# A change to a kernel

A Trainium2 kernel in Tile. Each change is traced through the code before it is run; then its result is given, and at the end why.

## The inputs

From the reference program:

~~~python
kernel_name = 'mk_adj_resnorm_d2_adj_1024_38a92d'
def setup_inputs(seed: int = 0):
    np.random.seed(seed)
    _w = jnp.asarray
    def _rec_inputs():
        import jax
        import jax.numpy as jnp
        _gk = jax.random.key(seed)
        x = -0.0003929 + 0.9999 * jax.random.normal(jax.random.fold_in(_gk, 1), (32, 512, 1024), jnp.float32)
        _w = (1.0 + jnp.arange(512, dtype=jnp.float32)) ** -0.5
        _w = _w / _w.mean()
        _pij = jnp.clip(0.0625 * _w[:, None] * _w[None, :], 0.0, 1.0)
        _a = jax.random.uniform(jax.random.fold_in(_gk, 2), (512, 512)) < _pij
        _a = jnp.logical_or(_a, jnp.swapaxes(_a, -1, -2))
        _a = jnp.logical_or(_a, jnp.eye(512, dtype=bool))
        _af = _a.astype(jnp.float32)
        _af = _af * jax.random.uniform(jax.random.fold_in(_gk, 3), (512, 512), jnp.float32, 0.05, 0.198159)
        adj = _af
        return x, adj
    x, adj = _rec_inputs()
    def _L0_gnn_setup():
        import jax, jax.numpy as jnp
        import numpy as np
        NEG_SLOPE = 0.01
        key = jax.random.key(seed)
        k1, k2, k3, k4, k5 = jax.random.split(key, 5)
        B, C, N, O = (32, 512, 1024, 512)
        x = jax.random.normal(k1, (B, C, N), dtype=jnp.float32)
        wq = jax.random.normal(k2, (C,), dtype=jnp.float32) * (1.0 / np.sqrt(C))
        wk = jax.random.normal(k3, (C,), dtype=jnp.float32) * (1.0 / np.sqrt(C))
        wm = jax.random.normal(k4, (O, C), dtype=jnp.float32) * (1.0 / np.sqrt(C))
        bm = jax.random.normal(k5, (O,), dtype=jnp.float32) * 0.01
        return {'x': x, 'wq': wq, 'wk': wk, 'wm': wm, 'bm': bm}
    _L0_gnn_all = _L0_gnn_setup()
    _L0_gnn_in = {k: v for k, v in _L0_gnn_all.items() if k in ('wq', 'wk', 'bm', )}
    del _L0_gnn_all
    def _L1_gnn_setup():
        import jax, jax.numpy as jnp
        import numpy as np
        DIM = 199
        K_HOP = 3
        def _khop_support(n, k):
            A = np.eye(n, dtype=np.float64)
            idx = np.arange(n)
            A[idx, (idx + 1) % n] = 1.0
            A[(idx + 1) % n, idx] = 1.0
            S = np.linalg.matrix_power(A, k)
            return (S > 0).astype(np.float32)
        key = jax.random.key(seed)
        kx, kk = jax.random.split(key)
        batch, n, f = (256, DIM, 1024)
        x = jax.random.normal(kx, (batch, n, f), dtype=jnp.float32)
        support = jnp.asarray(_khop_support(n, K_HOP))
        limit = float(np.sqrt(6.0 / (n + n)))
        kernel = jax.random.uniform(kk, (n, n), minval=-limit, maxval=limit, dtype=jnp.float32)
        bias = jnp.zeros((f,), dtype=jnp.float32)
        return {'x': x, 'support': support, 'kernel': kernel, 'bias': bias}
    _L1_gnn_all = _L1_gnn_setup()
    _L1_gnn_in = {k: v for k, v in _L1_gnn_all.items() if k in ('bias', )}
    del _L1_gnn_all
    return {
        "x": x,
        "adj": adj,
        "L0_gnn_wq": _L0_gnn_in["wq"],
        "L0_gnn_wk": _L0_gnn_in["wk"],
        "L0_gnn_bm": _L0_gnn_in["bm"],
        "L1_gnn_bias": _L1_gnn_in["bias"],
    }
~~~

## The kernel

This version passes the check below.

~~~python
from contextlib import ExitStack
import concourse.bass as bass
import concourse.tile as tile
from concourse import mybir
from concourse.masks import make_identity
from concourse._compat import with_exitstack
F32 = mybir.dt.float32
BF16 = mybir.dt.bfloat16
I8 = mybir.dt.int8
U32 = mybir.dt.uint32
AF = mybir.ActivationFunctionType
ALU = mybir.AluOpType
AX = mybir.AxisListType
NEG_SLOPE = 0.01
EPS = 1e-5
TINY = 2.0**-126
FAR = -1e30
@with_exitstack
def gat_gcn_resnorm_kernel(
    ctx: ExitStack,
    tc: tile.TileContext,
    x: bass.AP,
    adj: bass.AP,
    wq: bass.AP,
    wk: bass.AP,
    bm: bass.AP,
    bias: bass.AP,
    out: bass.AP,
):
    nc = tc.nc
    P = 128
    B, C, N = x.shape
    CT = C // P
    NT = N // P
    H = 512
    NH = N // H
    CE = C // 2 + 1
    ZW = C + 2
    G = P // 2
    RH = 60
    R = 2 * RH
    NB = N // R + 1
    LAST = N - (NB - 1) * R
    TL = 48
    NS = 2 * ((NB - 1) * RH + TL)
    const = ctx.enter_context(tc.tile_pool(name="const", bufs=1))
    xpool = ctx.enter_context(tc.tile_pool(name="xpool", bufs=12))
    tpool = ctx.enter_context(tc.tile_pool(name="tpool", bufs=2))
    gpool = ctx.enter_context(tc.tile_pool(name="gpool", bufs=1))
    ypool = ctx.enter_context(tc.tile_pool(name="ypool", bufs=4))
    vpool = ctx.enter_context(tc.tile_pool(name="vpool", bufs=4))
    junk = ctx.enter_context(tc.tile_pool(name="junk", bufs=1))
    small = ctx.enter_context(tc.tile_pool(name="small", bufs=3))
    ps_mm = ctx.enter_context(tc.tile_pool(name="ps_mm", bufs=3, space=bass.MemoryType.PSUM))
    ps_t = ctx.enter_context(tc.tile_pool(name="ps_t", bufs=1, space=bass.MemoryType.PSUM))
    dram = ctx.enter_context(tc.tile_pool(name="dram", bufs=1, space=bass.MemoryType.DRAM))
    ident = const.tile([P, P], F32, name="ident")
    make_identity(nc, ident)
    mhalf = const.tile([P, 1], F32, name="mhalf")
    nc.vector.memset(mhalf, -0.5)
    adj_sb = const.tile([P, CT, C], F32, name="adj_sb")
    nc.sync.dma_start(out=adj_sb, in_=adj.rearrange("(r p) c -> p r c", p=P))
    wq_sb = const.tile([P, CT], F32, name="wq_sb")
    nc.scalar.dma_start(out=wq_sb, in_=wq.rearrange("(t p) -> p t", p=P))
    wk_sb = const.tile([P, CT], F32, name="wk_sb")
    nc.scalar.dma_start(out=wk_sb, in_=wk.rearrange("(t p) -> p t", p=P))
    bm_sb = const.tile([P, CT], F32, name="bm_sb")
    nc.scalar.dma_start(out=bm_sb, in_=bm.rearrange("(t p) -> p t", p=P))
    bias_bc = const.tile([P, N], F32, name="bias_bc")
    nc.scalar.dma_start(out=bias_bc, in_=bias.partition_broadcast(P))
    tri = const.tile([P, 2, G], F32, name="tri")
    nc.vector.memset(tri, 1.0)
    for half in range(2):
        p0 = half * G
        nc.gpsimd.affine_select(
            out=tri[p0 : p0 + G, 0, :], in_=tri[p0 : p0 + G, 0, :], pattern=[[-2, G]],
            compare_op=ALU.is_ge, fill=0.0, base=half * RH, channel_multiplier=1,
        )
        nc.gpsimd.affine_select(
            out=tri[p0 : p0 + G, 1, :], in_=tri[p0 : p0 + G, 1, :], pattern=[[2, G]],
            compare_op=ALU.is_ge, fill=0.0, base=-2 - half * RH, channel_multiplier=-1,
        )
    nc.vector.memset(tri[:, :, 0:1], 1.0)
    for row, i in ((0, 0), (G, 1)):
        nc.vector.memset(tri[row : row + 1, i, :], 1.0)
        nc.vector.memset(tri[row : row + 1, 1 - i, :], 0.0)
    el = const.tile([P, 2], F32, name="el")
    nc.vector.memset(el[:, 0:1], 1.0)
    nc.vector.memset(el[:, 1:2], NEG_SLOPE)
    nc.vector.memset(el[0:1, :], 0.0)
    nc.vector.memset(el[G : G + 1, :], 0.0)
    nel = const.tile([P, 2], F32, name="nel")
    nc.vector.tensor_scalar(nel, el, -1.0, None, ALU.mult)
    first = const.tile([P, 2 * N - P], BF16, name="first")
    nc.vector.memset(first, TINY)
    nc.gpsimd.affine_select(
        out=first, in_=first, pattern=[[-1, 2 * N - P]], compare_op=ALU.is_ge,
        fill=0.0, base=N - P - 1, channel_multiplier=1,
    )
    zrow = const.tile([P, NT, ZW], F32, name="zrow")
    zs = const.tile([P, NB, ZW], F32, name="zs")
    nc.vector.memset(zs, 0.0)
    nc.vector.memset(zs[:, :, 0:1], FAR)
    nc.vector.memset(zs[:, :, C + 1 : ZW], 1.0)
    for row in (0, G):
        nc.vector.memset(zs[row : row + 1, :, C + 1 : ZW], 0.0)
    xs = {}
    def load(b, ct):
        xt = xpool.tile([P, N], F32, name=f"x_{b}_{ct}", tag="x")
        nc.sync.dma_start(out=xt, in_=x[b, ct * P : (ct + 1) * P, :])
        xs.setdefault(b, []).append(xt)
    for b in range(3):
        for ct in range(CT):
            load(b, ct)
    tdb = [dram.tile([3 * NS, ZW], F32, name=f"td{i}", tag=f"td{i}") for i in range(2)]
    for td in tdb:
        nc.sync.dma_start(
            out=td.rearrange("(s u) c -> s u c", u=3)[N:NS, 0, :], in_=zs[P + N - NS : P, 0, :]
        )
        odd = td.rearrange("(s w u) c -> s w (u c)", w=2, u=3)
        for r in range(0, NS // 2, P):
            n = min(P, NS // 2 - r)
            nc.sync.dma_start(
                out=odd[r : r + n, 1, ZW : 3 * ZW],
                in_=zs[0:n, 0:2, :].rearrange("p j c -> p (j c)"),
            )
    wmT = const.tile([P, CT, ZW], F32, name="wmT")
    for ct in range(CT):
        pt = ps_mm.tile([P, C], F32, name=f"pt_{ct}", tag="mm")
        for ot in range(CT):
            nc.tensor.transpose(
                pt[:, ot * P : (ot + 1) * P], adj_sb[:, ot, ct * P : (ct + 1) * P], ident
            )
        if ct % 2:
            nc.scalar.copy(wmT[:, ct, 1 : C + 1], pt)
        else:
            nc.vector.tensor_copy(wmT[:, ct, 1 : C + 1], pt)
    nc.vector.tensor_copy(wmT[:, :, 0], wq_sb)
    nc.vector.tensor_copy(wmT[:, :, C + 1], wk_sb)
    w1 = adj_sb
    nc.vector.tensor_tensor(w1, adj_sb, adj_sb, ALU.mult)
    for ct in range(CT):
        nc.vector.tensor_tensor(
            w1[:, ct, ct * P : (ct + 1) * P], w1[:, ct, ct * P : (ct + 1) * P], ident, ALU.add
        )
    info = {}
    ys = {}
    vs = {}
    ranks = {}
    due = {}
    gs = {}
    us = {}
    ops = {}
    zps = {}
    tabs = {}
    tds = {}
    mixes = {}
    bws = {}
    def project(b, nt, part):
        xb = xs[b]
        if part == 0:
            zps[b, nt] = ps_mm.tile([P, 2, H], F32, name=f"zp_{b}_{nt}", tag="mm")
        zp = zps[b, nt]
        for ct in range(part * CT // 2, (part + 1) * CT // 2):
            for h in range(2):
                nc.tensor.matmul(
                    zp[:, h, 0:CE],
                    xb[ct][:, nt * P : (nt + 1) * P],
                    wmT[:, ct, h * CE : (h + 1) * CE],
                    start=(ct == 0),
                    stop=(ct == CT - 1),
                )
        if part == 1:
            nc.scalar.copy(
                zrow[:, nt, :].rearrange("p (h c) -> p h c", h=2), zps.pop((b, nt))[:, :, 0:CE]
            )
    def spread(b):
        qb = ps_mm.tile([P, N], F32, name=f"qb_{b}", tag="mm")
        for nt in range(NT):
            nc.tensor.transpose(
                qb[:, nt * P : (nt + 1) * P], zrow[:, nt, 0:1].to_broadcast([P, P]), ident
            )
        qs = junk.tile([P, N], F32, name=f"qs_{b}", tag="qs")
        nc.scalar.copy(qs, qb)
        kc = small.tile([P, NT], F32, name=f"kc_{b}", tag="kc")
        nc.vector.tensor_copy(kc, zrow[:, :, C + 1])
        nc.vector.memset(zrow[:, :, C + 1], 1.0)
        td = tdb[b % 2]
        rank = small.tile([P, NT], F32, name=f"rank_{b}", tag="rank")
        ranki = small.tile([P, NT], U32, name=f"ranki_{b}", tag="ranki")
        sgn = small.tile([P, NT], F32, name=f"sgn_{b}", tag="sgn")
        qmax = small.tile([P, 1], F32, name=f"qmax_{b}", tag="qmax")
        bw = small.tile([P, 2], F32, name=f"bw_{b}", tag="bw")
        ranks[b] = (rank, ranki)
        tds[b] = td
        bws[b] = bw
        info[b] = (qs, kc, sgn, qmax)
    def place(b, nt):
        rank, ranki = ranks[b]
        qs = info[b][0]
        o = N - P - nt * P
        lt = junk.tile([P, N], I8, name=f"lt_{b}_{nt}", tag="lt")
        nc.vector.scalar_tensor_tensor(
            lt, qs, zrow[:, nt, 0:1], first[:, o : o + N],
            ALU.subtract, ALU.is_lt, accum_out=rank[:, nt : nt + 1],
        )
        nc.vector.tensor_scalar(ranki[:, nt : nt + 1], rank[:, nt : nt + 1], 3.0, None, ALU.mult)
    def send(b, nt):
        td, ranki = tds[b], ranks[b][1]
        sc = nc.gpsimd.indirect_dma_start(
            out=td[:, :],
            out_offset=bass.IndirectOffsetOnAxis(ap=ranki[:, nt : nt + 1], axis=0),
            in_=zrow[:, nt, :],
            in_offset=None,
            bounds_check=3 * N - 3,
            oob_is_err=False,
        )
        tc.declare_no_dep(sc.ins, group=f"sc_{b}", reason="ranks are distinct")
        tc.add_to_no_dep_group(f"sc_{b}", sc.ins)
    def order(b, nt):
        place(b, nt)
        send(b, nt)
    def top(b):
        qs, kc, sgn, qmax = info[b]
        nc.vector.tensor_reduce(qmax, qs, AX.X, ALU.max)
        nc.vector.tensor_scalar(bws[b], nel, qmax, None, ALU.mult)
    def count(b, nt):
        qs, kc, sgn, qmax = info[b]
        sg = junk.tile([P, N], I8, name=f"sg_{b}_{nt}", tag="sg")
        nc.scalar.activation(
            sg, qs, AF.Sign, bias=kc[:, nt : nt + 1], accum_out=sgn[:, nt : nt + 1]
        )
    def share(b):
        qs, kc, sgn, qmax = info[b]
        half = small.tile([P, NT], U32, name=f"half_{b}", tag="half")
        nc.vector.tensor_scalar(half, sgn, -0.25, 0.25 * N - 0.25, ALU.mult, ALU.add)
        idx = small.tile([P, NT], U32, name=f"idx_{b}", tag="idx")
        nc.vector.tensor_scalar(idx, half, 2.0, None, ALU.mult)
        t = small.tile([P, 2, NT], F32, name=f"tk_{b}", tag="tk")
        nc.vector.tensor_scalar(t[:, 0, :], kc, qmax, 0.0, ALU.add, ALU.min)
        nc.vector.tensor_scalar(t[:, 1, :], kc, qmax, 0.0, ALU.add, ALU.max)
        tl = small.tile([P, NT], F32, name=f"tl_{b}", tag="tl")
        nc.vector.scalar_tensor_tensor(tl, t[:, 0, :], NEG_SLOPE, t[:, 1, :], ALU.mult, ALU.add)
        ac = small.tile([P, NT, 3], F32, name=f"ac_{b}", tag="ac")
        nc.scalar.activation(ac[:, :, 1], t[:, 0, :], AF.Exp, scale=1.0 - NEG_SLOPE)
        nc.scalar.activation(ac[:, :, 2], t[:, 1, :], AF.Exp, scale=NEG_SLOPE - 1.0)
        info[b] = (idx, ac, kc, tl)
    def fetch(b):
        zd = tds[b].rearrange("(s u) c -> s u c", u=3)
        full = zd[0 : (NB - 1) * R, 0, :].rearrange("(j q p) c -> q p j c", q=2, p=RH)
        for half in range(2):
            r = (NB - 1) * R + half * RH
            n = min(RH, N - r)
            nc.sync.dma_start(
                out=zs[half * G + 1 : half * G + 1 + n, NB - 1, :], in_=zd[r : r + n, 0, :]
            )
        for j0, j1 in ((0, 2), (NB - 2, NB - 1), (2, NB - 2)):
            for half in range(2):
                nc.sync.dma_start(
                    out=zs[half * G + 1 : half * G + 1 + RH, j0:j1, :],
                    in_=full[half, :, j0:j1, :],
                )
    def weigh(b, part):
        bw = bws[b]
        if part == 0:
            w = small.tile([P, 2, NB], F32, name=f"w_{b}", tag="w")
            lt = junk.tile([P, 2, NB, G], F32, name=f"lw_{b}", tag="lw")
            tabs[b] = (lt, w)
        lt, w = tabs[b]
        some = ((NB - 2, NB), (0, 2)) if part == 0 else ((0, NB - 2), (2, NB))
        for i, (j0, j1) in enumerate(some):
            nc.scalar.activation(
                w[:, i, j0:j1], zs[:, j0:j1, 0], AF.Exp,
                bias=bw[:, i : i + 1], scale=el[:, i : i + 1],
            )
        for i, (j0, j1) in enumerate(some):
            nc.vector.tensor_tensor(
                lt[:, i, j0:j1],
                tri[:, i, :].unsqueeze(1).to_broadcast([P, j1 - j0, G]),
                w[:, i, j0:j1].unsqueeze(2).to_broadcast([P, j1 - j0, G]),
                ALU.mult,
            )
    def table(b, step):
        lt, td = tabs[b][0], tds[b].rearrange("(s w u) c -> s w u c", w=2, u=3)
        tp = ps_t.tile([P, 2, H], F32, name=f"tp_{b}_{step}", tag="t")
        js = (NB - 1 - step, step)
        for h in range(2):
            for i, j in enumerate(js):
                nc.tensor.matmul(
                    tp[i * G : (i + 1) * G, h, 0:CE], lt[:, i, j, :],
                    zs[:, j, h * CE : (h + 1) * CE], start=True, stop=True,
                )
        ts = tpool.tile([P, ZW], F32, name=f"ts_{b}_{step}", tag="ts")
        nc.scalar.copy(ts.rearrange("p (h c) -> p h c", h=2), tp[:, :, 0:CE])
        for i, j in enumerate(js):
            to = j - 1 + 2 * i
            if 0 <= to < NB and i == 0:
                nc.gpsimd.tensor_copy(zs[0:1, to, 1:ZW], ts[0:1, 1:ZW])
            elif 0 <= to < NB:
                nc.scalar.copy(zs[G : G + 1, to, 1:ZW], ts[G : G + 1, 1:ZW])
        for i, j in enumerate(js):
            n = RH if j < NB - 1 else TL
            nc.sync.dma_start(
                out=td[j * RH : j * RH + n, 0, 1 + i, :], in_=ts[i * G + 1 : i * G + 1 + n, :]
            )
    def pick(b, mt):
        idx = info[b][0]
        if mt == 0:
            gs[b] = gpool.tile([P, NT, 3 * ZW], F32, name=f"g_{b}", tag="g")
        nc.gpsimd.indirect_dma_start(
            out=gs[b][:, mt, :],
            out_offset=None,
            in_=tds[b].rearrange("(s u) c -> s (u c)", u=3),
            in_offset=bass.IndirectOffsetOnAxis(ap=idx[:, mt : mt + 1], axis=0),
            bounds_check=N,
            oob_is_err=False,
        )
    def shares(b, k0=0, k1=NT):
        idx, ac, kc, tl = info[b]
        if k0 == 0:
            g = gs.pop(b).rearrange("p k (u c) -> p k u c", u=3)
            ra = small.tile([P, NT, 3], F32, name=f"ra_{b}", tag="ra")
            mixes[b] = (g, ra)
        g, ra = mixes[b]
        n, ks = k1 - k0, slice(k0, k1)
        t = small.tile([P, NT], F32, name=f"s_{b}_{k0}", tag="s")[:, 0:n]
        den = small.tile([P, NT], F32, name=f"den_{b}_{k0}", tag="den")[:, 0:n]
        nc.vector.tensor_tensor(t, g[:, ks, 0, 0], kc[:, ks], ALU.add)
        nc.vector.scalar_tensor_tensor(t, t, NEG_SLOPE, t, ALU.mult, ALU.max)
        nc.vector.tensor_tensor(t, t, tl[:, ks], ALU.subtract)
        nc.scalar.activation(ac[:, ks, 0], t, AF.Exp)
        nc.vector.tensor_tensor(ra[:, ks], g[:, ks, :, C + 1], ac[:, ks], ALU.mult)
        nc.vector.tensor_reduce(den, ra[:, ks], AX.X, ALU.add)
        nc.vector.reciprocal(den, den)
        nc.vector.tensor_tensor(
            ra[:, ks], ac[:, ks], den.unsqueeze(2).to_broadcast([P, n, 3]), ALU.mult
        )
    def scale(b, some):
        g, ra = mixes[b]
        for k in some:
            u = g[:, k, 1, 1 : C + 1]
            nc.scalar.activation(u, u, AF.Copy, scale=ra[:, k, 1:2])
    def gain(b, some):
        g, ra = mixes[b]
        for k in some:
            u = g[:, k, 1, 1 : C + 1]
            for i in (2, 0):
                nc.vector.scalar_tensor_tensor(
                    u, g[:, k, i, 1 : C + 1], ra[:, k, i : i + 1], u, ALU.mult, ALU.add
                )
            us.setdefault(b, []).append(u)
    def stats(key, t):
        who = "_".join(str(i) for i in key)
        st = small.tile([P, NH, 6], F32, name=f"st_{who}", tag="st")
        for h in range(NH):
            nc.vector.bn_stats(st[:, h, :], t[:, h * H : (h + 1) * H])
        mv = small.tile([P, 2], F32, name=f"mv_{who}", tag="mv")
        nc.vector.bn_aggr(mv, st)
        due[key] = [t, mv]
    def root(*key):
        mv = due[key][1]
        rs = small.tile([P, 1], F32, name="rs_" + "_".join(str(i) for i in key), tag="rs")
        nc.gpsimd.tensor_scalar(rs, mv[:, 1:2], EPS, None, ALU.add)
        nc.gpsimd.tensor_tensor(rs, rs, mhalf, ALU.pow)
        due[key].append(rs)
    def shift(*key):
        t, mv, rs = due[key]
        nb = small.tile([P, 1], F32, name="nb_" + "_".join(str(i) for i in key), tag="nb")
        nc.vector.scalar_tensor_tensor(nb, mv[:, 0:1], -1.0, rs, ALU.mult, ALU.mult)
        due[key].append(nb)
    def apply(*key):
        t, mv, rs, nb = due.pop(key)
        nc.scalar.activation(t, t, AF.Identity, bias=nb, scale=rs)
    def turn(b, ot):
        ub = us[b]
        op = ps_mm.tile([P, N], F32, name=f"op_{b}_{ot}", tag="mm")
        for mt in range(NT):
            nc.tensor.transpose(
                op[:, mt * P : (mt + 1) * P], ub[mt][:, ot * P : (ot + 1) * P], ident
            )
        t = ypool.tile([P, N], F32, name=f"y_{b}_{ot}", tag="y")
        nc.scalar.activation(t, op, AF.Relu, bias=bm_sb[:, ot : ot + 1])
        ys.setdefault(b, []).append(t)
    def join(b, ot):
        if ot > 0:
            shift(0, b, ot - 1)
        t = ys[b][ot]
        nc.vector.tensor_tensor(t, t, xs[b][ot], ALU.add)
        stats((0, b, ot), t)
        if ot > 0:
            apply(0, b, ot - 1)
    def layer1(b, mt, h):
        yt = ys[b]
        if h == 0:
            ops[b, mt] = ps_mm.tile([P, N], F32, name=f"o1_{b}_{mt}", tag="mm")
        op = ops[b, mt]
        for ct in range(CT):
            nc.tensor.matmul(
                op[:, h * H : (h + 1) * H],
                w1[:, ct, mt * P : (mt + 1) * P],
                yt[ct][:, h * H : (h + 1) * H],
                start=(ct == 0),
                stop=(ct == CT - 1),
            )
    def layer1g(b, mts, ct):
        yt = ys[b]
        for mt in mts:
            if ct == 0:
                ops[b, mt] = ps_mm.tile([P, N], F32, name=f"o1_{b}_{mt}", tag="mm")
            for h in range(NH):
                nc.tensor.matmul(
                    ops[b, mt][:, h * H : (h + 1) * H],
                    w1[:, ct, mt * P : (mt + 1) * P],
                    yt[ct][:, h * H : (h + 1) * H],
                    start=(ct == 0),
                    stop=(ct == CT - 1),
                )
    def stats1(b, mt):
        t = vpool.tile([P, N], F32, name=f"v_{b}_{mt}", tag="v")
        nc.vector.tensor_tensor(t, ops.pop((b, mt)), bias_bc, ALU.add)
        stats((1, b, mt), t)
        vs[b, mt] = t
    def store(b, mt):
        nc.sync.dma_start(out=out[b, mt * P : (mt + 1) * P, :], in_=vs.pop((b, mt)))
    def last(b, mt):
        op = ops.pop((b, mt))
        t = vpool.tile([P, N], F32, name=f"v_{b}_{mt}", tag="v")
        st = small.tile([P, NH, 6], F32, name=f"st_1_{b}_{mt}", tag="st")
        mv = small.tile([P, 2], F32, name=f"mv_1_{b}_{mt}", tag="mv")
        halves = [slice(h * H, (h + 1) * H) for h in range(NH)]
        for h, some in enumerate(halves):
            nc.vector.tensor_tensor(t[:, some], op[:, some], bias_bc[:, some], ALU.add)
            nc.vector.bn_stats(st[:, h, :], t[:, some])
            if h == 0:
                shift(1, b, mt - 1)
                apply(1, b, mt - 1)
                store(b, mt - 1)
        nc.vector.bn_aggr(mv, st)
        due[1, b, mt] = [t, mv]
        root(1, b, mt)
        shift(1, b, mt)
        t, mv, rs, nb = due.pop((1, b, mt))
        nc.scalar.activation(t[:, halves[0]], t[:, halves[0]], AF.Identity, bias=nb, scale=rs)
        nc.vector.tensor_scalar(
            t[:, halves[1]], t[:, halves[1]], rs, nb, ALU.mult, ALU.add
        )
        for some in halves:
            nc.sync.dma_start(out=out[b, mt * P : (mt + 1) * P, some], in_=t[:, some])
    def begin():
        for z in range(NT):
            project(0, z, 0)
            project(0, z, 1)
        spread(0)
        for nt in range(NT):
            order(0, nt)
        top(0)
        fetch(0)
        for z in range(NT):
            project(1, z, 0)
            project(1, z, 1)
            count(0, z)
        share(0)
        weigh(0, 0)
        weigh(0, 1)
        spread(1)
        for z in range(NT):
            project(2, z, 0)
            if 2 * z < NB:
                table(0, 2 * z)
            if z < NT // 2:
                order(1, 2 * z)
            project(2, z, 1)
            if 2 * z + 1 < NB:
                table(0, 2 * z + 1)
            if z < NT // 2:
                order(1, 2 * z + 1)
            if z == NT // 2:
                for mt in range(NT):
                    pick(0, mt)
                top(1)
                fetch(1)
            if z >= NT // 2:
                for nt in range(3 * z - 12, min(3 * z - 9, NT)):
                    count(1, nt)
        spread(2)
        share(1)
    def opening():
        place(2, 0)
        weigh(1, 0)
        place(2, 1)
        place(2, 2)
        table(1, 0)
        table(1, 1)
        weigh(1, 1)
        shares(0, 0, NT // 2)
        for k in range(NT // 2):
            scale(0, [k])
            gain(0, [k])
            if k % 2:
                table(1, 2 + k // 2)
        shares(0, NT // 2, NT)
        for k in range(NT // 2, NT):
            scale(0, [k])
            gain(0, [k])
            if k % 2:
                table(1, 2 + k // 2)
        for nt in range(3):
            send(2, nt)
        for ot in range(CT):
            turn(0, ot)
            if ot < NB - 6:
                table(1, 6 + ot)
            join(0, ot)
            root(0, 0, ot)
            load(3, ot)
        shift(0, 0, CT - 1)
        apply(0, 0, CT - 1)
        for mt in range(NT):
            pick(1, mt)
        for nt in range(3, NT):
            place(2, nt)
            send(2, nt)
        for nt in range(NT):
            count(2, nt)
        top(2)
        fetch(2)
        for ct in range(CT):
            layer1g(0, range(CT - 1), ct)
        for mt in range(CT - 1):
            stats1(0, mt)
            root(1, 0, mt)
        for ct in range(CT):
            layer1g(0, (CT - 1,), ct)
        shift(1, 0, 0)
        apply(1, 0, 0)
    def slot(s):
        new, mid, old = s + 2, s + 1, s - 1
        tz = NT // 2
        for z in range(NT):
            step = 2 * (z - tz)
            project(new, z, 0)
            if z == 0:
                stats1(old, CT - 1)
                shares(s)
                shift(1, old, 1)
                shift(1, old, 2)
                scale(s, range(NT // 2))
            if step >= 0:
                table(mid, step)
            if z == 6:
                root(0, s, 1)
                turn(s, 2)
            project(new, z, 1)
            if z == 0:
                root(1, old, CT - 1)
                apply(1, old, 1)
                gain(s, range(2))
                store(old, 0)
                store(old, 1)
            if z == 1:
                gain(s, range(2, NT // 2))
                scale(s, range(NT // 2, NT))
                apply(1, old, 2)
                store(old, 2)
            if z == 2:
                shift(1, old, CT - 1)
                weigh(mid, 0)
                weigh(mid, 1)
                gain(s, range(NT // 2, 6))
                apply(1, old, CT - 1)
                store(old, CT - 1)
            if z == 3:
                gain(s, range(6, NT))
                share(mid)
            if z == 5:
                root(0, s, 0)
            if z in (4, 5):
                turn(s, z - 4)
            if z == 6:
                turn(s, 3)
            if step >= 0:
                table(mid, step + 1)
            if z in (4, 5):
                join(s, z - 4)
            if z == 6:
                join(s, 2)
                root(0, s, 2)
                join(s, 3)
                root(0, s, 3)
            if z == 7:
                shift(0, s, CT - 1)
                apply(0, s, CT - 1)
            if new + 1 < B and z in (5, 6):
                load(new + 1, z - 5)
        table(mid, NB - 1)
        spread(new)
        if new + 1 < B:
            for ct in (2, 3):
                load(new + 1, ct)
        for h in range(CT * NH):
            layer1(s, h // NH, h % NH)
            if h < 3:
                for nt in range(3 * h, min(3 * h + 3, NT)):
                    order(new, nt)
                    count(new, nt)
            if h == 2:
                stats1(s, 0)
                root(1, s, 0)
                top(new)
            if h == 3:
                for mt in range(NT):
                    pick(mid, mt)
                fetch(new)
            if h == 4:
                stats1(s, 1)
                root(1, s, 1)
                shift(1, s, 0)
                apply(1, s, 0)
            if h == 6:
                stats1(s, 2)
                root(1, s, 2)
            if h == 6 and new == B - 1:
                weigh(new, 0)
                weigh(new, 1)
                table(new, 0)
    def end():
        s, mid, old = B - 2, B - 1, B - 3
        table(mid, 1)
        stats1(old, CT - 1)
        root(1, old, CT - 1)
        shares(s, 0, NT // 2)
        for k in range(NT // 2):
            scale(s, [k])
            gain(s, [k])
            if k % 2:
                table(mid, 2 + k // 2)
        shares(s, NT // 2, NT)
        for k in range(NT // 2, NT):
            scale(s, [k])
            gain(s, [k])
            if k % 2:
                table(mid, 2 + k // 2)
        for mt in range(1, CT):
            shift(1, old, mt)
            apply(1, old, mt)
        for mt in range(CT):
            store(old, mt)
        share(mid)
        for ot in range(CT):
            turn(s, ot)
            if ot < NB - 6:
                table(mid, 6 + ot)
            join(s, ot)
            root(0, s, ot)
        shift(0, s, CT - 1)
        apply(0, s, CT - 1)
        for mt in range(NT):
            pick(mid, mt)
        for ct in range(CT):
            layer1g(s, range(CT - 1), ct)
        for mt in range(CT - 1):
            stats1(s, mt)
            root(1, s, mt)
        for ct in range(CT):
            layer1g(s, (CT - 1,), ct)
        for mt in range(CT - 1):
            shift(1, s, mt)
        for k0, k1 in ((0, 4), (4, 6), (6, NT)):
            shares(mid, k0, k1)
            scale(mid, range(k0, k1))
            gain(mid, range(k0, k1))
            if k0 == 4:
                stats1(s, CT - 1)
                root(1, s, CT - 1)
                apply(1, s, 0)
                apply(1, s, 1)
        for ot in range(CT):
            turn(mid, ot)
            join(mid, ot)
            root(0, mid, ot)
        shift(0, mid, CT - 1)
        apply(0, mid, CT - 1)
        shift(1, s, CT - 1)
        apply(1, s, 2)
        apply(1, s, CT - 1)
        for mt in range(CT):
            store(s, mt)
        for ct in range(CT):
            layer1g(mid, range(CT - 1), ct)
        for ct in range(CT):
            layer1g(mid, (CT - 1,), ct)
        for mt in range(CT - 1):
            stats1(mid, mt)
            root(1, mid, mt)
            if mt > 0:
                shift(1, mid, mt - 1)
                apply(1, mid, mt - 1)
                store(mid, mt - 1)
        last(mid, CT - 1)
    with tc.manual_schedule():
        begin()
        opening()
        for s in range(1, B - 2):
            slot(s)
        end()
_INS = ["x", "adj", "L0_gnn_wq", "L0_gnn_wk", "L0_gnn_bm", "L1_gnn_bias"]
_OUTS = [((32, 512, 1024), "float32")]
def kernel(**inputs):
    import numpy as _np
    import concourse.bacc as _bacc
    import concourse.tile as _tile
    from concourse import mybir as _mybir
    from concourse.bass_utils import run_bass_kernel_spmd as _run
    nc = _bacc.Bacc("TRN2", target_bir_lowering=False, num_devices=1)
    arrays, args = {}, []
    for name in _INS:
        a = _np.ascontiguousarray(inputs[name])
        arrays[f"in_{name}_dram"] = a
        args.append(nc.dram_tensor(f"in_{name}_dram", a.shape, _mybir.dt.from_np(a.dtype), kind="ExternalInput").ap())
    for i, (shape, dtype) in enumerate(_OUTS):
        dt = _mybir.dt.from_np(_np.dtype(dtype))
        args.append(nc.dram_tensor(f"out_{i}_dram", shape, dt, kind="ExternalOutput").ap())
    with _tile.TileContext(nc) as tc:
        gat_gcn_resnorm_kernel(tc, *args)
    r = _run(nc, [arrays], core_ids=[0])
    got = tuple(r.results[0][f"out_{i}_dram"] for i in range(len(_OUTS)))
    return got[0]
~~~

## The check

Each version is built for the chip and then run in the instruction-level simulator with its race detector on. The run must end, and the outputs must be finite and agree with the reference within bounds. A version can fail by a data race, a semaphore race, a deadlock, NaN or inf, wrong values, a read of memory that it has not written, or a refusal by the build. The simulator fills memory that was never written with NaN and refuses most reads of bytes that still belong to an earlier tile. Tile gives a tile its slot at its first write; tiles of one tag take their slots in the order in which the code first writes them, while other ready work may be reordered; a deadlock over slots is found when the kernel is built.

## Change 1, to the kernel above

~~~diff
--- before.py
+++ after.py
@@ -389,32 +389,22 @@
         stats((0, b, ot), t)
         if ot > 0:
             apply(0, b, ot - 1)
-    def layer1(b, mt, h):
+    def layer1(b, mt, h, cts=range(CT)):
         yt = ys[b]
-        if h == 0:
+        if (b, mt) not in ops:
             ops[b, mt] = ps_mm.tile([P, N], F32, name=f"o1_{b}_{mt}", tag="mm")
-        op = ops[b, mt]
-        for ct in range(CT):
+        for ct in cts:
             nc.tensor.matmul(
-                op[:, h * H : (h + 1) * H],
+                ops[b, mt][:, h * H : (h + 1) * H],
                 w1[:, ct, mt * P : (mt + 1) * P],
                 yt[ct][:, h * H : (h + 1) * H],
                 start=(ct == 0),
                 stop=(ct == CT - 1),
             )
     def layer1g(b, mts, ct):
-        yt = ys[b]
         for mt in mts:
-            if ct == 0:
-                ops[b, mt] = ps_mm.tile([P, N], F32, name=f"o1_{b}_{mt}", tag="mm")
             for h in range(NH):
-                nc.tensor.matmul(
-                    ops[b, mt][:, h * H : (h + 1) * H],
-                    w1[:, ct, mt * P : (mt + 1) * P],
-                    yt[ct][:, h * H : (h + 1) * H],
-                    start=(ct == 0),
-                    stop=(ct == CT - 1),
-                )
+                layer1(b, mt, h, (ct,))
     def stats1(b, mt):
         t = vpool.tile([P, N], F32, name=f"v_{b}_{mt}", tag="v")
         nc.vector.tensor_tensor(t, ops.pop((b, mt)), bias_bc, ALU.add)
@@ -531,133 +521,126 @@
             root(1, 0, mt)
         for ct in range(CT):
             layer1g(0, (CT - 1,), ct)
-        shift(1, 0, 0)
-        apply(1, 0, 0)
+        shares(1, 0, NT // 2)
+        scale(1, range(NT // 2))
+        gain(1, range(NT // 2))
     def slot(s):
         new, mid, old = s + 2, s + 1, s - 1
-        tz = NT // 2
+        tz, oz = NT // 2, NT // 2 - 1
         for z in range(NT):
-            step = 2 * (z - tz)
+            step, ot = 2 * (z - tz), z - oz
             project(new, z, 0)
             if z == 0:
                 stats1(old, CT - 1)
-                shares(s)
+                shift(1, old, 0)
                 shift(1, old, 1)
                 shift(1, old, 2)
-                scale(s, range(NT // 2))
             if step >= 0:
                 table(mid, step)
-            if z == 6:
-                root(0, s, 1)
-                turn(s, 2)
+            if ot == 0:
+                turn(s, ot)
+            if 0 < ot <= CT:
+                root(0, s, ot - 1)
             project(new, z, 1)
             if z == 0:
                 root(1, old, CT - 1)
+                shares(s, NT // 2, NT)
+                apply(1, old, 0)
+            if z == 1:
+                scale(s, (4, 5))
+                gain(s, (4, 5))
+                shift(1, old, CT - 1)
                 apply(1, old, 1)
-                gain(s, range(2))
-                store(old, 0)
-                store(old, 1)
-            if z == 1:
-                gain(s, range(2, NT // 2))
-                scale(s, range(NT // 2, NT))
-                apply(1, old, 2)
-                store(old, 2)
             if z == 2:
-                shift(1, old, CT - 1)
                 weigh(mid, 0)
                 weigh(mid, 1)
-                gain(s, range(NT // 2, 6))
-                apply(1, old, CT - 1)
-                store(old, CT - 1)
-            if z == 3:
-                gain(s, range(6, NT))
-                share(mid)
-            if z == 5:
-                root(0, s, 0)
-            if z in (4, 5):
-                turn(s, z - 4)
-            if z == 6:
-                turn(s, 3)
+                scale(s, (6, 7))
+                gain(s, (6, 7))
+                apply(1, old, 2)
+            if 0 < ot < CT:
+                turn(s, ot)
             if step >= 0:
                 table(mid, step + 1)
-            if z in (4, 5):
-                join(s, z - 4)
-            if z == 6:
-                join(s, 2)
-                root(0, s, 2)
-                join(s, 3)
-                root(0, s, 3)
-            if z == 7:
+            if 0 <= ot < CT:
+                join(s, ot)
+            if z == 3:
+                share(mid)
+                apply(1, old, CT - 1)
+            if ot == CT:
                 shift(0, s, CT - 1)
                 apply(0, s, CT - 1)
-            if new + 1 < B and z in (5, 6):
-                load(new + 1, z - 5)
+            if z < CT:
+                store(old, z)
+            if new + 1 < B and 0 < ot <= CT:
+                load(new + 1, ot - 1)
+        spread(new)
+        layer1(s, 0, 0, range(0, CT // 2))
         table(mid, NB - 1)
-        spread(new)
-        if new + 1 < B:
-            for ct in (2, 3):
-                load(new + 1, ct)
+        layer1(s, 0, 0, range(CT // 2, CT))
         for h in range(CT * NH):
-            layer1(s, h // NH, h % NH)
+            if h > 0:
+                layer1(s, h // NH, h % NH)
             if h < 3:
                 for nt in range(3 * h, min(3 * h + 3, NT)):
-                    order(new, nt)
+                    place(new, nt)
                     count(new, nt)
+                    if h == 0:
+                        send(new, nt)
             if h == 2:
+                for mt in range(NT):
+                    pick(mid, mt)
+                for nt in range(3, NT):
+                    send(new, nt)
                 stats1(s, 0)
                 root(1, s, 0)
                 top(new)
-            if h == 3:
-                for mt in range(NT):
-                    pick(mid, mt)
                 fetch(new)
             if h == 4:
                 stats1(s, 1)
                 root(1, s, 1)
-                shift(1, s, 0)
-                apply(1, s, 0)
             if h == 6:
                 stats1(s, 2)
                 root(1, s, 2)
-            if h == 6 and new == B - 1:
-                weigh(new, 0)
-                weigh(new, 1)
-                table(new, 0)
+                shares(mid, 0, NT // 2)
+                scale(mid, range(NT // 2))
+                gain(mid, range(NT // 2))
     def end():
         s, mid, old = B - 2, B - 1, B - 3
-        table(mid, 1)
         stats1(old, CT - 1)
         root(1, old, CT - 1)
-        shares(s, 0, NT // 2)
-        for k in range(NT // 2):
-            scale(s, [k])
-            gain(s, [k])
-            if k % 2:
-                table(mid, 2 + k // 2)
         shares(s, NT // 2, NT)
+        for mt in range(CT - 1):
+            shift(1, old, mt)
         for k in range(NT // 2, NT):
             scale(s, [k])
             gain(s, [k])
             if k % 2:
-                table(mid, 2 + k // 2)
-        for mt in range(1, CT):
-            shift(1, old, mt)
-            apply(1, old, mt)
-        for mt in range(CT):
-            store(old, mt)
+                apply(1, old, k // 2 - 2)
+        weigh(mid, 0)
+        shift(1, old, CT - 1)
+        weigh(mid, 1)
         share(mid)
         for ot in range(CT):
             turn(s, ot)
-            if ot < NB - 6:
-                table(mid, 6 + ot)
+            if ot > 0:
+                table(mid, ot - 1)
             join(s, ot)
             root(0, s, ot)
+            if ot < 2:
+                apply(1, old, 2 + ot)
+        for mt in range(CT):
+            store(old, mt)
         shift(0, s, CT - 1)
         apply(0, s, CT - 1)
+        step = CT - 1
+        for ct in range(CT):
+            for mt in range(CT - 1):
+                layer1g(s, (mt,), ct)
+                if mt < 2 and step < NB:
+                    table(mid, step)
+                    step += 1
         for mt in range(NT):
             pick(mid, mt)
-        for ct in range(CT):
-            layer1g(s, range(CT - 1), ct)
         for mt in range(CT - 1):
             stats1(s, mt)
             root(1, s, mt)
@@ -665,15 +648,14 @@
             layer1g(s, (CT - 1,), ct)
         for mt in range(CT - 1):
             shift(1, s, mt)
-        for k0, k1 in ((0, 4), (4, 6), (6, NT)):
-            shares(mid, k0, k1)
-            scale(mid, range(k0, k1))
-            gain(mid, range(k0, k1))
-            if k0 == 4:
-                stats1(s, CT - 1)
-                root(1, s, CT - 1)
-                apply(1, s, 0)
-                apply(1, s, 1)
+        stats1(s, CT - 1)
+        root(1, s, CT - 1)
+        for k0 in range(0, NT, 2):
+            shares(mid, k0, k0 + 2)
+            scale(mid, range(k0, k0 + 2))
+            gain(mid, range(k0, k0 + 2))
+            if k0 < 6:
+                apply(1, s, k0 // 2)
         for ot in range(CT):
             turn(mid, ot)
             join(mid, ot)
@@ -681,7 +663,6 @@
         shift(0, mid, CT - 1)
         apply(0, mid, CT - 1)
         shift(1, s, CT - 1)
-        apply(1, s, 2)
         apply(1, s, CT - 1)
         for mt in range(CT):
             store(s, mt)
~~~

### Trace

1. The diff, hunk by hunk. Constants: CT=4, NT=8, NH=2, NB=9, B=32.
- Hunk 1: `layer1` gains `cts` and allocates `o1` (tag "mm", 3 slots of 2 banks) when `(b, mt) not in ops`; `layer1g` now calls it.
- Hunk 2, `opening`: drops `shift/apply(1,0,0)`; adds `shares/scale/gain` of batch 1, k 0..3 (tag "g", `small`).
- Hunk 2, `slot`: `turn/join(s, ot)` move to z=3..6; `shares(s,4,8)` at z=0; apply/store of `old` spread over z=0..3; loads at z=4..7 (tag "x", 12 slots); `spread(new)` moves before `table(mid, 8)`, which sits inside a split `layer1(s,0,0)`; `pick`, late `send`s and `fetch` at h=2; `shares(mid,0,4)` at h=6.
- Hunk 2, `end`: weigh and all nine tables of batch 31 move here.
- Hunks 3, 4: shares of batch 31 in pairs; `apply(1,s,0..2)` in that loop.

2. Does the split accumulation lose a partial sum? `layer1(s,0,0,range(0,2))` issues ct 0 with `start=True` and ct 1 into columns 0:512 of `o1`, one bank. `table(mid,8)` writes `tp` of pool `ps_t`, a separate live tile. Then ct 2, 3 accumulate with `start=False`. The Trainium skill, "PSUM — Partial Sum Buffer", states that a first matmul clears written-bits only in the bank holding its output, so neither `tp` nor h=1 (the other bank of `o1`) touches this group. In `end` the same holds for tables between ct passes. placeholder

3. Is every stored `v` tile normalised before its store? For `old`: stats1/root of mt 0..2 ran in the previous slot (or `opening` for batch 0). At z=0: `stats1(old,3)`, shift 0,1,2, root 3, apply 0, then `store(old,0)` at the end of the trip. z=1: shift 3, apply 1, store 1. z=2: apply 2, store 2. z=3: apply 3, store 3. In `end`, `k // 2 - 2` for k=5,7 gives 0,1; `2 + ot` gives 2,3; the stores follow. For batch 30, k0=0,2,4 applies 0,1,2 and apply 3 comes later. Each tile is applied exactly once.

4. Tag "nb" (3 slots), slot(1): nb(1,0,0), (1,0,1), (1,0,2) at z=0. The fourth, shift(1,0,3) at z=1, needs the slot freed by apply 0 at z=0, written earlier. At z=4 `join(s,1)` shifts (0,s,0), after applies 1..3. In `end`: three shifts, applies 0 and 1, then shift(1,29,3), with 2 and 3 live. join(ot=0) has no shift, then apply 2; join(ot=1) shifts one and applies it; apply 3. At most three are live. For batch 30: three shifts, applied in the k0 loop before `join(mid,1)`.

5. Tag "mv" (3 slots), last read by `shift`. Entering slot(s), mv of (1,old,0), (1,old,1) and (1,old,2) are all unshifted, because the early `shift(1,s,0)` at h=4 and in `opening` is removed. At z=0 `stats1(old,3)` comes first and calls `nc.vector.bn_aggr(mv, st)` on a fourth tile of tag "mv". Its slot frees only when `shift(1,old,0)` has read `mv[:, 0:1]`, and that instruction is written after it, also on VectorE.

6. Did the passing code ever hold four? In the old `slot`, shift(1,s,0) ran at h=4, so z=0 held mv 1, 2 and the new 3: three tiles. In old `opening`, three `stats1` then `shift(1,0,0)`; old `end` likewise shifted batch 30's three before `stats1(s,3)`, and batch 31 shifts mt-1 inside the loop. In `join`, `shift(0,b,ot-1)` precedes `stats`. The passing order kept the count at three or below; the new order reaches four at slot(1), z=0, with (1,0,0..3).

7. Can the shift run ahead of the blocked `bn_aggr`? Its inputs, mv(1,0,0) and rs from `root`, are ready, and it writes tag "nb", a different tag. Tile may reorder other ready work in general, which would free the slot. But the whole schedule sits under `with tc.manual_schedule():`. The name and the hand interleaving point to the written order being kept per engine; the Trainium skill, "PSUM — Partial Sum Buffer", states the VectorE queue is strict FIFO. With written order kept, `bn_aggr` waits for a release that depends on a later instruction in its own queue: a cycle over slots.

8. Tag "rs" (3 slots), last read by `apply`. Entering slot(1), rs of (1,0,0..2) are live. `root(1,old,3)` on GpSimd needs a fourth, freed by `apply(1,old,0)` on ScalarE, written after it. Before that apply on ScalarE stand the `zrow` copy and the Exp of `shares(s,4,8)`, neither of which waits on GpSimd work after the root; `pick` ran earlier. This one resolves across engines, once shift 0 has run. In the old code apply 0 came before z=0, in `opening` or at h=4, so the count of four rs tiles at z=0 of `slot` is also new.

9. `end` repeats the pattern of step 5: `stats1(old, CT - 1)` opens the function with mv (1,29,0..2) unshifted, and `shift(1, old, mt)` follows on VectorE.

10. Tag "g" (1 slot): `pick(mid)` at h=2 needs g of batch s released; its last readers are `turn(s,3)` transposes at z=6, earlier. `turn(s,0)` at z=3 needs all eight `us[s]` entries: k 0..3 from the previous slot, 4,5 at z=1, 6,7 at z=2, appended in order. `share(mid)` at z=3 replaces `info[mid]` before `pick` and `shares`. Closed by that order.

11. Tables of batch 31: `weigh(mid,0/1)` follow `fetch(31)` of slot(29). Steps 0,1,2 at ot=1..3; then step=3..8, two per ct for ct=0,1,2; `pick(mid)` follows step 8. All nine run in order. In `slot`, `table(mid,8)` reads `zs` before `fetch(new)` at h=2 rewrites it, and all eight `send(new)` precede the fetch; they target `tdb[new%2]`, not the table `pick(mid)` reads.

12. Tag "mm": `qb`, then `o1` 0,1; `o1` 2 at h=4 takes a slot after `stats1(s,0)` at h=2; `o1` 3 at h=6 after `stats1(s,1)` at h=4. Loads: `load(new+1, ot-1)` at z=4..7 reuses x of batch s, tile ot-1, read by `join(s,ot-1)` one trip earlier. Tag "y": turn at z=3 follows all of `layer1(old)`.

13. Weighing. Values, PSUM groups and the g, x, y, nb and mm tags close. The one open fault is tag "mv": four live tiles against `bufs=3` at slot(1), z=0, with the releasing `shift(1, old, 0)` written behind the waiting `bn_aggr` on the same engine. If the manual schedule keeps written order, the forecast is a slot deadlock found at build. If ready work of other tags is hoisted, the shift frees the slot and the version would pass; that possibility remains but is judged the less likely.

Verdict before the run: it deadlocks (chance of passing: 27 in 100).

### Result

The version deadlocked.

~~~text
DeadlockException: Deadlock detected!
Tile mv_1_0_3_1255 (needed by I-1256, InstBNStatsAggregate from kernel.py::358) is waiting for a slot of tag 'mv' of pool 'small' (bufs=3); all of that tag's slots are held by mv_1_0_0_1188, mv_1_0_1_1198, mv_1_0_2_1208.
Tile op_1_0_1336 (needed by I-1337, InstMatmult from kernel.py::378) is waiting for a slot of tag 'mm' of pool 'ps_mm' (bufs=3); all of that tag's slots are held by zp_3_1_1283, zp_3_2_1303, zp_3_3_1331.
If the tiles on a line above must be live at the same time, raise bufs= for their tag or give some of them another tag.
  line 704, in kernel: with _tile.TileContext(nc) as tc:
~~~

## Trying a fix

Steps 5 and 9. Tile mv_1_0_3 at I-1256 waits for mv_1_0_0, mv_1_0_1 or mv_1_0_2, with bufs=3; op_1_0 waits behind that stop. The repair must put `shift(1, old, 0)` before `stats1(old, CT - 1)`, in `slot` and `end`.

~~~diff
--- before.py
+++ after.py
@@ -532,6 +532,6 @@
             project(new, z, 0)
             if z == 0:
+                shift(1, old, 0)
                 stats1(old, CT - 1)
-                shift(1, old, 0)
                 shift(1, old, 1)
                 shift(1, old, 2)
@@ -607,8 +607,9 @@
     def end():
         s, mid, old = B - 2, B - 1, B - 3
+        shift(1, old, 0)
         stats1(old, CT - 1)
         root(1, old, CT - 1)
         shares(s, NT // 2, NT)
-        for mt in range(CT - 1):
+        for mt in range(1, CT - 1):
             shift(1, old, mt)
         for k in range(NT // 2, NT):
~~~

The shift reads the oldest mv before the fourth is written, so three suffice in both places. Tag nb still holds at most three before apply 0. The fourth rs, on GpSimd, waits for apply 0 on ScalarE, which needs nothing after that root, so this wait should resolve. The mm line should vanish once VectorE moves. A fault hidden later in `slot` or in the rebuilt `end` remains the main risk. Chance of passing: 86 in 100.

The patched version passed the check.

The run confirms that the two reorderings together clear both reported waits; the patched version was not run on a chip. No run tested the `slot` edit without the `end` edit, so the need for the latter rests on the count. The try says that the repair must be this move, which is too strict: the message also names a larger `bufs` or another tag, and neither was run. The patch cures the fault for the check. It gives up only the place of `stats1(old, CT - 1)`, and in `end` also that of `root(1, old, CT - 1)` and `shares(s, NT // 2, NT)`, ahead of the one small `shift(1, old, 0)`, keeps the rest of the change, and leaves no further place that the code shows to mend.

## Why change 1 failed

The rule that decides comes from the code and the message: a tile's first write waits when every slot of its tag is held, and if the releases of all those slots are written behind that write on the same engine, none of them ever comes if the written order is kept. The message shows that under `tc.manual_schedule()` the shifts were not moved ahead. Before the change, `shift(1, 0, 0)` in `opening` and `shift(1, s, 0)` at h == 4 kept the count within bufs=3.

On a chip. The build stops while the instructions are being ordered, so no program exists and nothing reaches a chip.

The trace in hindsight. Step 5 decided it. Step 7 rested on a guess about `tc.manual_schedule()`; the first result settles it: the shifts were not hoisted. Step 8's fourth "rs" tile still stands in the patched version, which passed, so it is no fault. Step 9's repeat in `end` is removed there too; whether it fails alone was not run.

Step 6 holds. Step 1 is false in saying that all nine tables of batch 31 move to `end`: tables 1 to 8 were there already, and only table 0 and the `weigh` calls move in. Steps 12 and 13 close "mm". The message shows a wait there, but it was downstream of "mv": the patched version keeps the same order of "mm" tiles and passed.

To carry over. When a change to a manually scheduled Tile kernel moves the last reader of a tagged tile later, or a first write of that tag earlier, count the live tiles of that tag at each new first write against `bufs`, across loop boundaries, and check that the releasing instruction neither stands behind the waiting one on the same engine nor depends, through other engines, on work that does.
